# A change to a kernel

A Trainium2 kernel in Tile for eight cores. Each change is traced through the code before it is run; then its result is given, and at the end why.

## The inputs

From the reference program:

~~~python
kernel_name = 'mk_hybrid_d1_jaxref_r4_c8ff23'
~~~

The reference program's inputs, by name, type and shape, before any split over the cores:

~~~text
L0_attn_a_x: bfloat16 [2, 2048, 512]
L0_attn_a_conv_w: bfloat16 [3, 512, 384]
L0_attn_a_conv_b: bfloat16 [384]
L0_attn_a_wq: bfloat16 [128, 8, 64]
L0_attn_a_bq: bfloat16 [8, 64]
L0_attn_a_wk: bfloat16 [128, 8, 64]
L0_attn_a_bk: bfloat16 [8, 64]
L0_attn_a_wv: bfloat16 [128, 8, 64]
L0_attn_a_bv: bfloat16 [8, 64]
L0_attn_a_wo: bfloat16 [8, 64, 128]
L0_attn_a_bo: bfloat16 [128]
L0_attn_a_proj_w: bfloat16 [128, 512]
L0_attn_a_proj_b: bfloat16 [512]
L0_attn_b_Wq: bfloat16 [512, 512]
L0_attn_b_Wk: bfloat16 [512, 512]
L0_attn_b_Wv: bfloat16 [512, 512]
L0_attn_b_Wo: bfloat16 [512, 512]
L0_ffn_A: bfloat16 [8, 64, 512]
L0_ffn_B: bfloat16 [8, 512, 64]
L0_ffn_Wr: bfloat16 [8, 512]
L0_ffn_br: bfloat16 [8]
~~~

## The kernel

This version passes the check below.

~~~python
import math
from contextlib import ExitStack
import concourse.bass as bass
from concourse import mybir
BF = mybir.dt.bfloat16
F32 = mybir.dt.float32
U32 = mybir.dt.uint32
ALU = mybir.AluOpType
AF = mybir.ActivationFunctionType
AX = mybir.AxisListType.X
NCH = 4
SW = 194
def input_shard_spec():
    return {}
class Plan:
    LAG = 0.2
    def __init__(self):
        self.free = {"pe": 0.0, "act": 0.0, "dve": 0.0, "pool": 0.0}
        self.live = []
        self.now = self.end = 0.0
        self.last = self.entry = self.dry = None
    def charge(self, eng, cost):
        if self.dry is not None:
            self.dry.append(eng)
            return
        begin = max(self.now, self.free.get(eng, 0.0))
        self.free[eng] = self.end = begin + cost
    def probe(self, stream):
        first, self.dry = [], []
        for _ in stream:
            first.append(self.dry[0] if self.dry else None)
            self.dry = []
        first.append(self.dry[0] if self.dry else None)
        self.dry = None
        return first
    def start(self, at, *parts, rank=0, eng=None):
        def stream():
            for g in parts:
                self.entry.steps = None
                if callable(g):
                    g = g()
                if isinstance(g, tuple):
                    first, g = g
                    if first:
                        self.entry.steps = iter(first[1:] + [None])
                        self.entry.eng = first[0]
                    yield self.now
                if g is not None:
                    yield from g
        entry = Stream()
        entry.ready, entry.gen, entry.rank, entry.steps, entry.eng, entry.base = at, stream(), rank, None, eng, eng
        self.live.append(entry)
        return entry
    def after(self, *entries, lag=0.0):
        while any(e in self.live for e in entries):
            yield self.now + 0.3
        yield self.now + lag
    def begin(self, e):
        if e.eng is None:
            return e.ready
        if e.eng == "any":
            return max(e.ready, min(self.free["act"], self.free["dve"]))
        return max(e.ready, self.free[e.eng])
    def run(self, until=None):
        while self.live and (until is None or until in self.live):
            e = min(self.live, key=lambda e: (self.begin(e), e.rank))
            self.now = self.end = e.ready
            self.entry = e
            started = e.steps
            try:
                t = next(e.gen)
                e.ready = self.end + self.LAG if t is None else t
                if e.steps is None:
                    e.eng = e.base
                elif started is e.steps:
                    e.eng = next(e.steps, None)
            except StopIteration:
                self.live.remove(e)
class Stream:
    pass
class Metered:
    def __init__(self, plan, eng, key):
        self.plan, self.eng, self.key, self.last = plan, eng, key, None
    def __getattr__(self, name):
        f = getattr(self.eng, name)
        if name == "partition_id":
            return f
        def call(*args, **kw):
            p = self.plan
            if p.dry is not None:
                return p.charge(self.key, 0.0)
            if p.last is not self.key and p.end > p.now:
                p.now = p.end + p.LAG
            p.last = self.key
            o = args[0] if args else kw["out"]
            src = args[1] if len(args) > 1 and hasattr(args[1], "shape") else kw.get("in_", o)
            n = 1
            for d in (src if name == "tensor_reduce" else o).shape[1:]:
                n *= d
            if self.key == "pe":
                n = 128 if name == "transpose" else n
                c = max(n * 0.00048, 0.03)
            elif self.key == "act":
                c = 0.055 + 0.00084 * n
            elif self.key == "dve":
                fast = src.dtype == BF and name not in ("bn_stats", "copy_predicated")
                c = 0.07 + (0.00052 if fast else 0.00104) * n + (0.06 if n < 32 else 0.0)
            else:
                c = 0.5
            p.charge(self.key, c)
            return f(*args, **kw)
        return call
def kernel(tc, ins, outs):
    nc = tc.nc
    out = outs[0]
    plan = Plan()
    pe, act, dve, pool, sp = nc.tensor, nc.scalar, nc.vector, nc.gpsimd, nc.sync
    i = {k.replace("L0_", ""): v for k, v in ins.items()}
    x = i["attn_a_x"]
    cap = lambda *s: (slice(None),) * len(s)
    with ExitStack() as es:
        cst = es.enter_context(tc.sbuf_pool(name="cst", bufs=1))
        wk = es.enter_context(tc.sbuf_pool(name="wk", bufs=4))
        mix = es.enter_context(tc.sbuf_pool(name="mix", bufs=1))
        def T(name, shape, dt=BF):
            return cst.tile(shape, dt, name=name)
        def M(name, shape, kb, dt=BF, **kw):
            return mix.tile(shape, dt, name=name, offset=1024 * kb, **kw)
        act.preload_act_table_set("natural_log_exp_and_others")
        pid = sp.partition_id()
        b_id = pid // 4
        c_id = pid % 4
        x_all = M("x_all", [128, NCH, 512], 29)
        xv = x.rearrange("b (j c p) d -> b c p j d", j=4, c=4)[bass.ds(b_id, 1), bass.ds(c_id, 1)]
        xv = xv.rearrange("b c p j d -> (b c p) j d")
        sp.dma_start(out=x_all[:, 0:1, :], in_=xv[:, 0:1, :])
        cw = M("cw", [128, 3, 4, 384], 20)
        cwv = i["attn_a_conv_w"].rearrange("w (k p) m -> p w k m", p=128)
        for w in range(3):
            act.dma_start(out=cw[:, w], in_=cwv[:, w])
        xh = T("xh", [8, 512])
        xf = x.rearrange("b t d -> (b t) d")
        base = b_id * 2048 + c_id * 128
        sp.dma_start(out=xh[0:2, :], in_=xf[bass.ds((base + 4094) % 4096, 2), :])
        for j in range(1, NCH):
            sp.dma_start(out=xh[2 * j : 2 * j + 2, :], in_=xf[bass.ds(base + (512 * j - 2), 2), :])
        brow = T("brow", [13, 128])
        act.dma_start(out=brow[0:3, :], in_=i["attn_a_conv_b"].rearrange("(m p) -> m p", p=128))
        act.dma_start(out=brow[3:7, :], in_=i["attn_a_bq"].rearrange("(m h) k -> m (h k)", h=2))
        act.dma_start(out=brow[7:11, :], in_=i["attn_a_bv"].rearrange("(m h) k -> m (h k)", h=2))
        act.dma_start(out=brow[11:12, :], in_=i["attn_a_bo"].rearrange("(m p) -> m p", p=128))
        wqa, wka, wva = T("wqa", [128, 512]), T("wka", [128, 512]), T("wva", [128, 512])
        for t, n in ((wqa, "wq"), (wka, "wk"), (wva, "wv")):
            sp.dma_start(out=t[:], in_=i["attn_a_" + n].rearrange("d h k -> d (h k)"))
        sp.dma_start(out=x_all[:, 1:4, :], in_=xv[:, 1:4, :])
        woa = T("woa", [128, 4, 128])
        sp.dma_start(out=woa[:], in_=i["attn_a_wo"].rearrange("(m h) k o -> (h k) m o", h=2))
        pw = T("pw", [128, 512])
        sp.dma_start(out=pw[:], in_=i["attn_a_proj_w"][:, :])
        pb = T("pb", [128, 512])
        sp.dma_start(out=pb[:], in_=i["attn_a_proj_b"].rearrange("(o d) -> o d", o=1).partition_broadcast(128))
        brr = T("brr", [128, 8])
        sp.dma_start(out=brr[:], in_=i["ffn_br"].rearrange("(o d) -> o d", o=1).partition_broadcast(128))
        wr = T("wr", [8, 512])
        sp.dma_start(out=wr[:], in_=i["ffn_Wr"][:, :])
        araw = M("araw", [128, 4, 512], 16)
        sp.dma_start(out=araw[:], in_=i["ffn_A"].rearrange("(m e) r d -> (e r) m d", e=2))
        braw_in, braw = M("braw_in", [128, 8, 4, 64], 8), M("braw", [128, 4, 8, 64], 12)
        sp.dma_start(out=braw_in[:].rearrange("p e o r -> p e (o r)"), in_=i["ffn_B"].rearrange("e (p o) r -> p e (o r)", o=4))
        wqk, wqk_in = T("wqk", [128, 4, 8, 2, 64]), M("wqk_in", [128, 4, 2, 512], 0)
        sp.dma_start(out=wqk_in[:, :, 0, :], in_=i["attn_b_Wq"].rearrange("(k p) m -> p k m", p=128))
        sp.dma_start(out=wqk_in[:, :, 1, :], in_=i["attn_b_Wk"].rearrange("(k p) m -> p k m", p=128))
        wvb, wob = T("wvb", [128, 4, 512]), T("wob", [128, 4, 512])
        sp.dma_start(out=wvb[:], in_=i["attn_b_Wv"].rearrange("(k p) m -> p k m", p=128))
        sp.dma_start(out=wob[:], in_=i["attn_b_Wo"].rearrange("(k p) m -> p k m", p=128))
        idf = T("idf", [128, 128])
        dve.memset(idf[:], 0.0)
        pool.affine_select(out=idf[:], in_=idf[:], compare_op=ALU.not_equal, fill=1.0, base=0, pattern=[[-1, 128]], channel_multiplier=1)
        cmask = T("cmask", [128, 512])
        dve.memset(cmask[:], 0.0)
        pool.affine_select(out=cmask[:], in_=cmask[:], compare_op=ALU.is_ge, fill=-1e9, base=0, pattern=[[0, 4], [-1, 128]], channel_multiplier=1)
        eps, neghalf = T("eps", [128, 1], F32), T("neghalf", [128, 1], F32)
        dve.memset(neghalf[:], -0.5)
        dve.memset(eps[:], 1e-5)
        pool.tensor_copy(braw[:], braw_in[:].rearrange("p e o r -> p o e r"))
        for q in range(2):
            pool.tensor_copy(wqk[:, :, :, q, :], wqk_in[:, :, q, :].rearrange("p k (r d) -> p k r d", d=64))
        iota8 = T("iota8", [128, 8], F32)
        pool.iota(iota8[:], pattern=[[1, 8]], base=0, channel_multiplier=0, allow_small_or_imprecise_dtypes=True)
        one, fut = T("one", [128, 2, 128]), T("fut", [128, 2, 128])
        dve.memset(one[:], 1.0)
        pool.affine_select(out=fut[:], in_=one[:], compare_op=ALU.is_gt, fill=0.0, base=0, pattern=[[0, 2], [-1, 128]], channel_multiplier=1)
        hm = T("hm", [8, 8], F32)
        dve.memset(hm[:], 1.0)
        dve.memset(hm[0:2, 0:1], 0.0)
        dve.memset(hm[0:2, 4:5], 0.0)
        e_sel = T("e_sel", [128, 255])
        dve.memset(e_sel[:], 0.0)
        dve.memset(e_sel[:, 127:128], 1.0)
        send = [T(f"send{j}", [128, 8, SW]) for j in range(NCH)]
        recv = [T(f"recv{j}", [128, 8, SW]) for j in range(NCH)]
        crecv = [T(f"crecv{j}", [128, 8, 64]) for j in range(NCH)]
        orecv = [T(f"orecv{j}", [128, 8, 512]) for j in range(NCH)]
        vha = T("vha", [128, NCH, 8, 65])
        dve.memset(vha[:, :, :, 64:65], 1.0)
        for j in range(NCH):
            dve.memset(send[j][:, :, 128:SW].rearrange("p s (h v) -> p s h v", v=33)[:, :, :, 32:33], 1.0)
        xnT = M("xnT", [128, 4, NCH, 130], 33)
        x2 = [T(f"x2_{j}", [128, 512], F32) for j in range(NCH)]
        bias, biasb, bqs = T("bias", [128, 12], F32), T("biasb", [128, 12]), T("bqs", [128, 4], F32)
        pbx = M("pbx", [128, 512], 38, F32)
        AT, BS = T("AT", [128, 4, 512]), T("BS", [128, 4, 512])
        wrT = T("wrT", [128, 4, 8])
        qs = [T(f"qs{j}", [128, 512]) for j in range(NCH)]
        kp = [T(f"kp{j}", [128, 4, 512]) for j in range(NCH)]
        for j in range(NCH):
            pool.memset(kp[j][:].rearrange("p u t -> p (u t)").bitcast(U32), 0)
        shared = [t[:] for t in recv + crecv + orecv]
        cc = es.enter_context(tc.collective(replica_groups=[list(range(8))], shared_outs=shared, sems=12))
        psum = es.enter_context(tc.psum_pool(name="ps", bufs=1))
        pair = [psum.tile([128, 2, 512], F32, name=f"pair{n}") for n in range(4)]
        scr = [T(f"scr{j}", [128, 3, 1024]) for j in range(NCH)]
        tiny = [T(f"tiny{j}", [128, 256], F32) for j in range(NCH)]
        tiny_n = [0] * NCH
        def view(flat, shape, dt):
            n = 1
            for d in shape:
                n *= d
            if dt == BF and flat.dtype != BF:
                flat = flat.bitcast(BF)
            flat = flat[:, 0:n]
            if len(shape) == 1:
                return flat
            names = "abcd"[: len(shape)]
            return flat.rearrange(f"p ({' '.join(names)}) -> p {' '.join(names)}", **dict(zip(names, shape)))
        warm, late_phase = [False], [False]
        def keep_warm(bank, begin):
            if plan.dry is not None:
                return
            if not warm[0]:
                return
            n = min(int((begin - plan.free.get("pe", begin) - 0.1) / 0.131), 10)
            for _ in range(n):
                nc.tensor.matmul(bank[:, 0:256], lhsT=idf[:], rhs=cmask[:, 0:256], start=True, stop=True, skip_group_check=True)
        class Banks:
            def __init__(self, *banks, j=0):
                self.banks, self.n, self.j, self.m = banks, 0, j, 0
            def __call__(self, shape, dt=F32):
                b = self.banks[self.n % len(self.banks)]
                self.n += 1
                begin = plan.end + plan.LAG if plan.last != "pe" and plan.end > plan.now else plan.now
                keep_warm(pair[b // 2][:, b % 2, :], begin)
                return view(pair[b // 2][:, b % 2, :], shape[1:], dt)
            def sm(self, n, dt=F32):
                at = tiny_n[self.j]
                tiny_n[self.j] += n
                a = tiny[self.j][:, at : at + n]
                return a if dt == F32 else a.bitcast(dt)
            def sb(self, shape, dt=BF):
                self.m += 1
                return view(scr[self.j][:, self.m % 3, :], shape[1:], dt)
        def evac(o, i_):
            if plan.dry is not None:
                return plan.charge("any", 0.0)
            n = 1
            for d in o.shape[1:]:
                n *= d
            fast = i_.dtype == BF
            a = max(plan.free.get("act", 0), plan.now) + 0.055 + 0.00084 * n + (1.0 if late_phase[0] else 0.0)
            d = max(plan.free.get("dve", 0), plan.now) + 0.07 + (0.00052 if fast else 0.00104) * n
            (act.copy if a < d else dve.tensor_copy)(o, i_)
        pe, act, dve = Metered(plan, pe, "pe"), Metered(plan, act, "act"), Metered(plan, dve, "dve")
        mpool = Metered(plan, pool, "pool")
        def setup_bias(ps):
            tp = ps([128, 128], BF)
            pe.transpose(tp[:, 0:13], brow[:], idf[0:13, 0:13])
            dve.tensor_copy(bias[:], tp[:, 0:12])
            dve.tensor_copy(biasb[:], bias[:])
            yield
            pq = ps([128, 8])
            for m in range(4):
                pe.matmul(pq[:, m : m + 1], lhsT=wqa[:, m * 128 : (m + 1) * 128], rhs=biasb[:, 0:1], start=True, stop=True)
                pe.matmul(pq[:, 4 + m : 5 + m], lhsT=wva[:, m * 128 : (m + 1) * 128], rhs=biasb[:, 2:3], start=True, stop=True)
            yield
            dve.tensor_tensor(bqs[:], pq[:, 0:4], bias[:, 3:7], ALU.add)
            dve.tensor_scalar(bqs[:], bqs[:], 0.125, None, ALU.mult)
            dve.tensor_tensor(biasb[:, 7:11], pq[:, 4:8], bias[:, 7:11], ALU.add)
        def setup_pb(ps):
            po = ps([128, 1])
            for m in range(4):
                pe.matmul(po[:], lhsT=woa[:, m, :], rhs=biasb[:, 7 + m : 8 + m], start=(m == 0), stop=(m == 3))
            yield
            bob = ps.sb([128, 128])
            dve.tensor_scalar(bob[:], po[:].broadcast_to([128, 128]), bias[:, 11:12], None, ALU.add)
            yield
            pp = ps([128, 512])
            pe.matmul(pp[:], lhsT=bob[:], rhs=pw[:], start=True, stop=True)
            dve.tensor_tensor(pbx[:], pp[:], pb[:], ALU.add)
            for j in range(NCH):
                pool.tensor_tensor(x2[j][:], x_all[:, j, :], pbx[:], ALU.add)
        def setup_ffn(ps):
            for k2 in range(2):
                tp = ps([128, 2, 4, 128], BF)
                for k in range(2):
                    for m in range(4):
                        pe.transpose(tp[:, k, m, :], araw[:, m, (2 * k2 + k) * 128 : (2 * k2 + k + 1) * 128], idf[:])
                yield
                dve.tensor_copy(AT[:, 2 * k2 : 2 * k2 + 2, :], tp[:].rearrange("p k m n -> p k (m n)"))
            for m2 in range(2):
                tp = ps([128, 2, 4, 128], BF)
                for m in range(2):
                    for o in range(4):
                        mm = 2 * m2 + m
                        pe.transpose(tp[:, m, o, :], braw[:, o, 2 * mm : 2 * mm + 2, :].rearrange("p e r -> p (e r)"), idf[:])
                yield
                dve.tensor_copy(BS[:, 2 * m2 : 2 * m2 + 2, :].rearrange("p m (n o) -> p m o n", o=4), tp[:])
            tp = ps([128, 4, 8], BF)
            for k in range(4):
                pe.transpose(tp[:, k, :], wr[:, k * 128 : (k + 1) * 128], idf[0:8, 0:8])
            yield
            dve.tensor_copy(wrT[:], tp[:])
        def layernorm(src, ps, n=128, on_pool=False):
            st = ps.sm(6)
            mv = ps.sm(2)
            rs = ps.sm(2)
            xn = ps.sb([128, 512])
            dve.bn_stats(st[0:n], src)
            dve.bn_aggr(mv[0:n], st[0:n])
            if on_pool:
                dve.tensor_scalar(rs[0:n, 0:1], mv[0:n, 1:2], 1e-5, None, ALU.add)
            yield
            if on_pool:
                mpool.tensor_tensor(rs[0:n, 1:2], rs[0:n, 0:1], neghalf[0:n], ALU.pow)
            else:
                act.activation(rs[0:n, 0:1], mv[0:n, 1:2], AF.Ln, bias=eps[0:n], scale=1.0)
                act.activation(rs[0:n, 1:2], rs[0:n, 0:1], AF.Exp, scale=-0.5)
            yield
            dve.tensor_scalar(xn[0:n], src, mv[0:n, 0:1], rs[0:n, 1:2], ALU.subtract, ALU.mult)
            return xn
        def transpose512(src, dst, ps):
            tp = ps([128, 4, 128], BF)
            for k in range(4):
                pe.transpose(tp[:, k, :], src[:, k * 128 : (k + 1) * 128], idf[:])
            yield
            evac(dst, tp[:])
            yield
        def halo(ps):
            xn = yield from layernorm(xh[:], ps, 8)
            yield
            xm = ps.sb([128, 512])
            dpid = dve.partition_id()
            dve.tensor_scalar(xm[0:8], xn[0:8], hm[:, bass.ds(dpid, 1)], None, ALU.mult)
            tp = ps([128, 4, 8], BF)
            for k in range(4):
                pe.transpose(tp[:, k, :], xm[0:8, k * 128 : (k + 1) * 128], idf[0:8, 0:8])
            yield
            dve.tensor_copy(xnT[:, :, :, 0:2], tp[:].rearrange("p k (j t) -> p k j t", t=2))
        def stage_a_ln(j, ps):
            xn = yield from layernorm(x_all[:, j, :], ps)
            yield from transpose512(xn, xnT[:, :, j, 2:130], ps)
        def stage_a(j, ps):
            pc = ps([128, 3, 128])
            yield
            for m in range(3):
                for w in range(3):
                    for k in range(4):
                        pe.matmul(pc[:, m, :], lhsT=cw[:, w, k, m * 128 : (m + 1) * 128], rhs=xnT[:, k, j, w : w + 128], start=(w == 0 and k == 0), stop=(w == 2 and k == 3))
            yield
            qkvT = ps.sb([128, 3, 128])
            act.copy(qkvT[:], pc[:])
            qk = ps.sb([128, 8, 128])
            yield
            ph = [ps([128, 4, 128]) for q in range(2)]
            for q, wt in ((0, wqa), (1, wka)):
                for m in range(4):
                    pe.matmul(ph[q][:, m, :], lhsT=wt[:, m * 128 : (m + 1) * 128], rhs=qkvT[:, q, :], start=True, stop=True)
            yield
            dve.scalar_tensor_tensor(qk[:, 0:4, :], ph[0][:], 0.125, bqs[:].unsqueeze(2).broadcast_to([128, 4, 128]), ALU.mult, ALU.add)
            act.copy(qk[:, 4:8, :], ph[1][:])
            yield
            pv = ps([128, 512])
            pe.matmul(pv[:], lhsT=qkvT[:, 2, :], rhs=wva[:], start=True, stop=True)
            yield
            vh = vha[:, j]
            act.copy(vh[:, :, 0:64], pv[:].rearrange("p (h d) -> p h d", h=8))
            yield
            sc = [ps([128, 4, 128]) for r in range(2)]
            for r in range(2):
                pe.matmul(sc[r][:].rearrange("p m s -> p (m s)"), lhsT=idf[:], rhs=cmask[:], start=True, stop=False, skip_group_check=True)
            for m in range(4):
                for r in range(2):
                    pe.matmul(sc[r][:, m, :], lhsT=qk[64 * r : 64 * r + 64, m, :], rhs=qk[64 * r : 64 * r + 64, 4 + m, :], start=False, stop=True, skip_group_check=True)
            yield
            nm = ps.sm(8)
            p = ps.sb([128, 8, 128])
            for r in range(2):
                dve.tensor_reduce(nm[:, 4 * r : 4 * r + 4], sc[r][:], AX, ALU.max, negate=True)
            yield
            for h in range(8):
                act.activation(p[:, h, :], sc[h // 4][:, h % 4, :], AF.Exp, bias=nm[:, h : h + 1], scale=1.0)
            yield
            tp = ps([128, 8, 128], BF)
            for h in range(8):
                pe.transpose(tp[:, h, :], p[:, h, :], idf[:])
            yield
            pT = ps.sb([128, 8, 128])
            dve.tensor_copy(pT[:], tp[:])
            ctx = ps.sb([128, 4, 2, 64])
            yield
            cx = [ps([128, 4, 65]) for r in range(2)]
            for r in range(2):
                for m in range(4):
                    pe.matmul(cx[r][:, m, :], lhsT=pT[:, 4 * r + m, :], rhs=vh[:, 2 * m + r, :], start=True, stop=True, skip_group_check=True)
            yield
            for r in range(2):
                rc = ps.sm(4)
                dve.reciprocal(rc[:], cx[r][:, :, 64])
                dve.tensor_tensor(ctx[:, :, r, :], cx[r][:, :, 0:64], rc[:].unsqueeze(2).broadcast_to([128, 4, 64]), ALU.mult)
            yield
            tp = ps([128, 4, 128], BF)
            for m in range(4):
                pe.transpose(tp[:, m, :], ctx[:, m].rearrange("p r d -> p (r d)"), idf[:])
            yield
            cxT = ps.sb([128, 4, 128])
            dve.tensor_copy(cxT[:], tp[:])
            yield
            pm = ps([128, 128])
            for m in range(4):
                pe.matmul(pm[:], lhsT=woa[:, m, :], rhs=cxT[:, m, :], start=(m == 0), stop=(m == 3))
            yield
            mh = ps.sb([128, 128])
            act.copy(mh[:], pm[:])
            yield
            po = ps([128, 512])
            pe.matmul(po[:], lhsT=mh[:], rhs=pw[:], start=True, stop=True)
            yield
            dve.tensor_tensor(x2[j][:], po[:], x2[j][:], ALU.add)
            yield
        def ffn(src, dst, ps, on_pool=False):
            xn = yield from layernorm(src, ps, on_pool=on_pool)
            xT = ps.sb([128, 4, 128])
            yield from transpose512(xn, xT[:], ps)
            pl = ps([128, 8])
            for k in range(4):
                pe.matmul(pl[:], lhsT=xT[:, k, :], rhs=wrT[:, k, :], start=(k == 0), stop=(k == 3))
            lg = ps.sm(8)
            mx = ps.sm(8)
            ix = ps.sm(8, U32)
            yield
            dve.tensor_tensor(lg[:], pl[:], brr[:], ALU.add)
            ph = ps([128, 512])
            for k in range(4):
                pe.matmul(ph[:], lhsT=xT[:, k, :], rhs=AT[:, k, :], start=(k == 0), stop=(k == 3))
                if k == 1:
                    yield
            dve.max_with_indices(mx[:], ix[:], lg[:])
            sm = ps.sm(4)
            dve.tensor_copy(sm[:, 2:3], ix[:, 0:1])
            g = ps.sm(8)
            dve.tensor_scalar(g[:], iota8[:], sm[:, 2:3], None, ALU.is_equal)
            dve.tensor_scalar(sm[:, 0:1], mx[:, 0:1], -1.0, math.log(64.0), ALU.mult, ALU.add)
            ex = ps.sm(8)
            act.activation(ex[:], lg[:], AF.Exp, bias=sm[:, 0:1], scale=1.0, accum_out=sm[:, 1:2])
            yield
            hs = ps.sb([128, 8, 64])
            dve.tensor_tensor(hs[:], ph[:].rearrange("p (e r) -> p e r", e=8), g[:].unsqueeze(2).broadcast_to([128, 8, 64]), ALU.mult)
            yield
            hT = ps.sb([128, 4, 128])
            yield from transpose512(hs[:].rearrange("p e r -> p (e r)"), hT[:], ps)
            py = ps([128, 512])
            for k in range(4):
                pe.matmul(py[:], lhsT=hT[:, k, :], rhs=BS[:, k, :], start=(k == 0), stop=(k == 3))
                if k % 2:
                    yield
            dve.reciprocal(sm[:, 3:4], sm[:, 1:2])
            dve.scalar_tensor_tensor(dst, py[:], sm[:, 3:4], src, ALU.mult, ALU.add)
            yield
        def qkv(j, ps):
            xn = yield from layernorm(x2[j][:], ps)
            xT = ps.sb([128, 4, 128])
            yield from transpose512(xn, xT[:], ps)
            for r2 in range(2):
                yield
                ph = ps([128, 4, 128])
                for r in range(4):
                    for k in range(4):
                        pe.matmul(ph[:, r, :], lhsT=wqk[:, k, 4 * r2 + r].rearrange("p q d -> p (q d)"), rhs=xT[:, k, :], start=(k == 0), stop=(k == 3))
                yield
                evac(send[j][:, 4 * r2 : 4 * r2 + 4, 0:128], ph[:])
            pv = ps([128, 512])
            for k in range(4):
                pe.matmul(pv[:], lhsT=xT[:, k, :], rhs=wvb[:, k, :], start=(k == 0), stop=(k == 3))
            yield
            evac(send[j][:, :, 128:SW].rearrange("p s (h d) -> p s h d", h=2)[:, :, :, 0:32], pv[:].rearrange("p (s h d) -> p s h d", s=8, h=2))
        def exchange_qkv(j):
            n = cc.remote_dma_broadcast_einops(recv[j][:], send[j][:], remote_sem=cc.sems[j], rearrange="R p S f -> S p R f")
            cc.wait_inc(cc.sems[j], n, acquire=[recv[j][:]])
            for b in range(2):
                pool.tensor_copy(qs[j][64 * b : 64 * b + 64, :].rearrange("p (c t) -> p c t", c=4), recv[j][0:64, 4 * b : 4 * b + 4, 0:128])
                for h in range(2):
                    u = 2 * b + h
                    pool.tensor_copy(kp[j][32 * u : 32 * u + 32, u, :].rearrange("p (c t) -> p c t", c=4), recv[j][64 + 32 * h : 96 + 32 * h, 4 * b : 4 * b + 4, 0:128])
        TV = T("TV", [128, 2, 66])
        sfx = M("sfx", [128, 16, 128], 12)
        pool.memset(sfx[:], 1.0)
        pool.affine_select(out=sfx[:], in_=sfx[:], compare_op=ALU.is_gt, fill=0.0, base=0, pattern=[[-1, 16], [0, 128]], channel_multiplier=1)
        csend_all = M("csend_all", [128, NCH, 8, 64], 16)
        csend = [csend_all[:, j] for j in range(NCH)]
        osend_all = M("osend_all", [128, NCH, 512], 20)
        osend = [osend_all[:, j] for j in range(NCH)]
        ACC, MISC = 2, 3
        queue, ends, step, pairs = [], [], [0], [0]
        tiny_att = Banks(j=0)
        def scores(j, b, t):
            r = max(0, t - 4 * j)
            n = 512 - 128 * r
            s = pair[pairs[step[0] % len(pairs)]]
            step[0] += 1
            for h in range(2):
                pe.matmul(s[:, h, 0:n], lhsT=kp[t // 4][:, 2 * b + h, t % 4 * 128 : t % 4 * 128 + 128], rhs=qs[j][:, r * 128 : 512], start=True, stop=True)
            return s, r, n
        def weights(j, b, t, s, r, n):
            p = M("pt", [128, 2, 512], 0, bufs=6)
            plan.now = plan.end
            act.activation(p[:, :, 0:n], s[:, :, 0:n], AF.Exp, scale=2048.0**-0.5)
            ends.append(plan.end)
            if t >= 4 * j:
                dve.copy_predicated(p[:, :, 0:128], fut[:].bitcast(mybir.dt.uint16), one[:])
            queue.append((j, b, t, p, r))
        acc = [None]
        def values(j, b, t, p, r):
            if t == 0:
                acc[0] = Banks(ACC)([128, 4, 2, 33])
            for h in range(2):
                for q in range(r, 4):
                    pe.matmul(acc[0][:, q, h, :], lhsT=p[:, h, (q - r) * 128 : (q - r + 1) * 128], rhs=recv[t // 4][:, 4 * b + t % 4, 128 + 33 * h : 161 + 33 * h], start=(t == 0 and h == 0 and q == 0), stop=(t == 4 * j + q), skip_group_check=True)
            if t == 4 * j + 3:
                if j >= 2:
                    suffix(j, b, acc[0], False)
                    normalise(j, b, acc[0])
                else:
                    dve.tensor_copy(raw[j][b][:], acc[0])
        def suffix(j, b, a, first):
            for r in range(4):
                pe.matmul(a[:, r].rearrange("p h d -> p (h d)"), lhsT=sfx[:, 4 * j + r, :], rhs=TV[:, b, :], start=(first and r == 0), stop=True, skip_group_check=True)
        def normalise(j, b, a):
            rc = tiny_att.sm(8).rearrange("p (q h) -> p q h", h=2)
            dve.reciprocal(rc[:], a[:, :, :, 32])
            dve.tensor_tensor(csend[j][:, 4 * b : 4 * b + 4, :].rearrange("p c (h d) -> p c h d", h=2), a[:, :, :, 0:32], rc[:].unsqueeze(3).broadcast_to([128, 4, 2, 32]), ALU.mult)
        def late(j):
            for b in range(2):
                a = Banks(MISC)([128, 4, 2, 33])
                suffix(j, b, a, True)
                yield
                dve.tensor_tensor(raw[j][b][:], a[:], raw[j][b][:], ALU.add)
                normalise(j, b, raw[j][b][:])
        def attention(j, flush=False):
            for b in range(2):
                for t in range(4 * j + 4):
                    s, r, n = scores(j, b, t)
                    weights(j, b, t, s, r, n)
                    depth = len(pairs)
                    if len(queue) > depth:
                        plan.now = plan.end = max(plan.free["pe"], ends[-1 - depth] + plan.LAG)
                        if queue[0][2] > 0 or len(queue) > depth + 1 or depth < 3:
                            values(*queue.pop(0))
                            if len(queue) > depth:
                                values(*queue.pop(0))
                    yield (ends[-depth] if len(ends) >= depth else 0.0) + plan.LAG
            while flush and queue:
                plan.now = plan.end = ends[-len(queue)] + plan.LAG
                values(*queue.pop(0))
        def exchange(j):
            n = cc.remote_dma_broadcast_einops(crecv[j][:], csend[j], remote_sem=cc.sems[4 + j], rearrange="R p S f -> S p R f")
            cc.wait_inc(cc.sems[4 + j], n, acquire=[crecv[j][:]])
        def tail(j, ps, busy):
            late_phase[0] = busy
            cT = ps.sb([128, 4, 128])
            yield from transpose512(crecv[j][:].rearrange("p r f -> p (r f)"), cT[:], ps)
            po = ps([128, 512])
            for k in range(4):
                pe.matmul(po[:], lhsT=cT[:, k, :], rhs=wob[:, k, :], start=(k == 0), stop=(k == 3))
                if k % 2:
                    yield
            dve.tensor_tensor(x2[j][:], po[:], x2[j][:], ALU.add)
            yield
            yield from ffn(x2[j][:], osend[j], ps, busy)
            if plan.dry is None:
                finish(j)
        def finish(j):
            n = cc.remote_dma_broadcast_einops(orecv[j][:], osend[j], remote_sem=cc.sems[8 + j], repeat="R p f -> S p R f")
            cc.wait_inc(cc.sems[8 + j], n, acquire=[orecv[j][:]])
            ov = out.rearrange("b (j c p) d -> j p b c d", j=4, c=4)[j]
            for b in range(2):
                sp.dma_start(out=ov[:, b], in_=orecv[j][:, 4 * b : 4 * b + 4, :])
        def totals():
            ptv = Banks(MISC)([128, 2, 66])
            for t in range(16):
                pe.matmul(ptv[:], lhsT=e_sel[:, 127 - t : 255 - t], rhs=recv[t // 4][:].rearrange("p (b c) f -> p b c f", b=2)[:, :, t % 4, 128:SW], start=(t == 0), stop=(t == 15))
                if t % 8 == 7:
                    yield
            dve.tensor_copy(TV[:], ptv[:])
        def chain(j, ps):
            yield from stage_a_ln(j, ps)
            yield from stage_a(j, ps)
            yield from ffn(x2[j][:], x2[j][:], ps)
            yield from qkv(j, ps)
            if plan.dry is None:
                exchange_qkv(j)
        raw = [[M(f"raw{j}_{b}", [128, 4, 2, 33], 24 + 2 * (2 * j + b), F32) for b in range(2)] for j in range(2)]
        slots = [Banks(2 * j, 2 * j + 1, j=j) for j in range(NCH)]
        E = mybir.EngineType
        es.enter_context(tc.manual_schedule(engines={E.PE, E.Activation, E.DVE, E.Pool}))
        start, after, run = plan.start, plan.after, plan.run
        h_chain = plan.probe(chain(0, Banks(0, 1)))
        h_tail = plan.probe(tail(0, Banks(0, 1), True))
        tiny_n[0], late_phase[0] = 0, False
        c0 = start(16.0, (None, chain(0, slots[0])), rank=0)
        h0 = start(16.2, halo(slots[2]))
        s0 = start(16.5, setup_bias(slots[3]), setup_pb(slots[3]), setup_ffn(slots[3]))
        c1 = start(19.0, (None, chain(1, slots[1])), rank=1)
        c2 = start(20.0, after(h0), (None, chain(2, slots[2])), rank=2)
        c3 = start(21.0, after(s0), (None, chain(3, slots[3])), rank=3)
        start(0, after(c2), lambda: pairs.append(2))
        start(0, after(c3), lambda: pairs.append(3))
        a1 = start(30.0, after(c0, c1, c2, lag=3.5), attention(0), attention(1), rank=9, eng="pe")
        x1 = start(30.0, after(c1, c3, lag=3.5), totals())
        a2 = start(30.0, after(a1, c2, x1), attention(2), rank=9, eng="pe")
        l1 = start(30.0, after(a1, x1, lag=2.5), late(0), lambda: exchange(0), late(1), lambda: exchange(1))
        t0 = start(30.0, after(l1, lag=3.0), (h_tail, tail(0, Banks(MISC, j=0), True)))
        t1 = start(30.0, after(t0), (h_tail, tail(1, Banks(MISC, j=1), True)))
        a3 = start(30.0, after(a2, x1), attention(3, True), rank=9, eng="pe")
        x2_ = start(30.0, after(a2, lag=3.0), lambda: exchange(2))
        t2 = start(30.0, after(x2_, t1, lag=3.0), (h_tail, tail(2, Banks(MISC, j=2), True)))
        x3 = start(30.0, after(a3, lag=0.7), lambda: exchange(3))
        t3 = start(30.0, after(x3, lag=3.0), (h_tail, tail(3, Banks(4, 5, j=3), False)))
        for nm in "c0 c1 c2 c3 a1 x1 l1 a2 t0 t1 a3 t2 t3".split():
            if nm in locals():
                run(locals()[nm]); print("PLAN", nm, round(plan.now,1), {k: round(v,1) for k, v in plan.free.items()})
        run(); print("PLAN end", plan.end)
~~~

## The check

Each version is built for the chip and then run in the instruction-level simulator with its race detector on. The run must end, and the outputs must be finite and agree with the reference within bounds. A version can fail by a data race, a semaphore race, a deadlock, NaN or inf, wrong values, a read of memory that it has not written, or a refusal by the build. The simulator fills memory that was never written with NaN and refuses most reads of bytes that still belong to an earlier tile. Tile gives a tile its slot at its first write; tiles of one tag take their slots in the order in which the code first writes them, while other ready work may be reordered; a deadlock over slots is found when the kernel is built.

## Change 1, to the kernel above

~~~diff
--- before.py
+++ after.py
@@ -9,6 +9,7 @@
 AF = mybir.ActivationFunctionType
 AX = mybir.AxisListType.X
 NCH = 4
+LIMIT = 60.0
 SW = 194
 def input_shard_spec():
     return {}
@@ -125,7 +126,7 @@
         def T(name, shape, dt=BF):
             return cst.tile(shape, dt, name=name)
         def M(name, shape, kb, dt=BF, **kw):
-            return mix.tile(shape, dt, name=name, offset=1024 * kb, **kw)
+            return mix.tile(shape, dt, name=name, offset=int(1024 * kb), **kw)
         act.preload_act_table_set("natural_log_exp_and_others")
         pid = sp.partition_id()
         b_id = pid // 4
@@ -149,7 +150,7 @@
         act.dma_start(out=brow[3:7, :], in_=i["attn_a_bq"].rearrange("(m h) k -> m (h k)", h=2))
         act.dma_start(out=brow[7:11, :], in_=i["attn_a_bv"].rearrange("(m h) k -> m (h k)", h=2))
         act.dma_start(out=brow[11:12, :], in_=i["attn_a_bo"].rearrange("(m p) -> m p", p=128))
-        wqa, wka, wva = T("wqa", [128, 512]), T("wka", [128, 512]), T("wva", [128, 512])
+        wqa, wka, wva = (M("wqa" if n == 0 else "wka" if n == 1 else "wva", [128, 512], 54 + n) for n in range(3))
         for t, n in ((wqa, "wq"), (wka, "wk"), (wva, "wv")):
             sp.dma_start(out=t[:], in_=i["attn_a_" + n].rearrange("d h k -> d (h k)"))
         sp.dma_start(out=x_all[:, 1:4, :], in_=xv[:, 1:4, :])
@@ -167,7 +168,7 @@
         sp.dma_start(out=araw[:], in_=i["ffn_A"].rearrange("(m e) r d -> (e r) m d", e=2))
         braw_in, braw = M("braw_in", [128, 8, 4, 64], 8), M("braw", [128, 4, 8, 64], 12)
         sp.dma_start(out=braw_in[:].rearrange("p e o r -> p e (o r)"), in_=i["ffn_B"].rearrange("e (p o) r -> p e (o r)", o=4))
-        wqk, wqk_in = T("wqk", [128, 4, 8, 2, 64]), M("wqk_in", [128, 4, 2, 512], 0)
+        wqk, wqk_in = M("wqk", [128, 4, 8, 2, 64], 41), M("wqk_in", [128, 4, 2, 512], 0)
         sp.dma_start(out=wqk_in[:, :, 0, :], in_=i["attn_b_Wq"].rearrange("(k p) m -> p k m", p=128))
         sp.dma_start(out=wqk_in[:, :, 1, :], in_=i["attn_b_Wk"].rearrange("(k p) m -> p k m", p=128))
         wvb, wob = T("wvb", [128, 4, 512]), T("wob", [128, 4, 512])
@@ -201,17 +202,17 @@
         recv = [T(f"recv{j}", [128, 8, SW]) for j in range(NCH)]
         crecv = [T(f"crecv{j}", [128, 8, 64]) for j in range(NCH)]
         orecv = [T(f"orecv{j}", [128, 8, 512]) for j in range(NCH)]
-        vha = T("vha", [128, NCH, 8, 65])
+        vha = M("vha", [128, NCH, 8, 65], 49)
         dve.memset(vha[:, :, :, 64:65], 1.0)
         for j in range(NCH):
             dve.memset(send[j][:, :, 128:SW].rearrange("p s (h v) -> p s h v", v=33)[:, :, :, 32:33], 1.0)
         xnT = M("xnT", [128, 4, NCH, 130], 33)
         x2 = [T(f"x2_{j}", [128, 512], F32) for j in range(NCH)]
         bias, biasb, bqs = T("bias", [128, 12], F32), T("biasb", [128, 12]), T("bqs", [128, 4], F32)
-        pbx = M("pbx", [128, 512], 38, F32)
+        pbx = M("pbx", [128, 512], 37.25, F32)
         AT, BS = T("AT", [128, 4, 512]), T("BS", [128, 4, 512])
         wrT = T("wrT", [128, 4, 8])
-        qs = [T(f"qs{j}", [128, 512]) for j in range(NCH)]
+        qs = T("qs", [128, NCH, 512])
         kp = [T(f"kp{j}", [128, 4, 512]) for j in range(NCH)]
         for j in range(NCH):
             pool.memset(kp[j][:].rearrange("p u t -> p (u t)").bitcast(U32), 0)
@@ -492,14 +493,33 @@
                 pe.matmul(pv[:], lhsT=xT[:, k, :], rhs=wvb[:, k, :], start=(k == 0), stop=(k == 3))
             yield
             evac(send[j][:, :, 128:SW].rearrange("p s (h d) -> p s h d", h=2)[:, :, :, 0:32], pv[:].rearrange("p (s h d) -> p s h d", s=8, h=2))
+        nrm = T("nrm", [128, 2, 4], F32)
+        def norms(j):
+            pn = Banks(MISC)([128, 8, 4])
+            for r in range(8):
+                pe.matmul(pn[:, r, :], lhsT=sq[j][:, r, :], rhs=ind[:], start=True, stop=True, skip_group_check=True)
+            yield
+            new = nrm[:] if j == 0 else guard_s.sm(8).rearrange("p (b g) -> p b g", b=2)
+            dve.tensor_reduce(new, pn[:].rearrange("p (b c) g -> p b g c", b=2), AX, ALU.max)
+            if j > 0:
+                dve.tensor_tensor(nrm[:], nrm[:], new, ALU.max)
         def exchange_qkv(j):
             n = cc.remote_dma_broadcast_einops(recv[j][:], send[j][:], remote_sem=cc.sems[j], rearrange="R p S f -> S p R f")
             cc.wait_inc(cc.sems[j], n, acquire=[recv[j][:]])
             for b in range(2):
-                pool.tensor_copy(qs[j][64 * b : 64 * b + 64, :].rearrange("p (c t) -> p c t", c=4), recv[j][0:64, 4 * b : 4 * b + 4, 0:128])
+                pool.tensor_copy(qs[64 * b : 64 * b + 64, j, :].rearrange("p (c t) -> p c t", c=4), recv[j][0:64, 4 * b : 4 * b + 4, 0:128])
                 for h in range(2):
                     u = 2 * b + h
                     pool.tensor_copy(kp[j][32 * u : 32 * u + 32, u, :].rearrange("p (c t) -> p c t", c=4), recv[j][64 + 32 * h : 96 + 32 * h, 4 * b : 4 * b + 4, 0:128])
+            pool.tensor_tensor(sq[j], recv[j][:, :, 0:128], recv[j][:, :, 0:128], ALU.mult)
+        ACC, MISC = 2, 3
+        guard_s = Banks(j=1)
+        sq = [send[j][:, :, 0:128] for j in range(NCH)]
+        ind = T("ind", [128, 4])
+        dve.memset(ind[:], 0.0)
+        for g in range(4):
+            dve.memset(ind[32 * g : 32 * g + 32, g : g + 1], 1.0)
+        unsafe, unsafe_i = T("unsafe", [128, 1]), T("unsafe_i", [1, 1], mybir.dt.int32)
         TV = T("TV", [128, 2, 66])
         sfx = M("sfx", [128, 16, 128], 12)
         pool.memset(sfx[:], 1.0)
@@ -508,7 +528,6 @@
         csend = [csend_all[:, j] for j in range(NCH)]
         osend_all = M("osend_all", [128, NCH, 512], 20)
         osend = [osend_all[:, j] for j in range(NCH)]
-        ACC, MISC = 2, 3
         queue, ends, step, pairs = [], [], [0], [0]
         tiny_att = Banks(j=0)
         def scores(j, b, t):
@@ -517,7 +536,7 @@
             s = pair[pairs[step[0] % len(pairs)]]
             step[0] += 1
             for h in range(2):
-                pe.matmul(s[:, h, 0:n], lhsT=kp[t // 4][:, 2 * b + h, t % 4 * 128 : t % 4 * 128 + 128], rhs=qs[j][:, r * 128 : 512], start=True, stop=True)
+                pe.matmul(s[:, h, 0:n], lhsT=kp[t // 4][:, 2 * b + h, t % 4 * 128 : t % 4 * 128 + 128], rhs=qs[:, j, r * 128 : 512], start=True, stop=True)
             return s, r, n
         def weights(j, b, t, s, r, n):
             p = M("pt", [128, 2, 512], 0, bufs=6)
@@ -570,7 +589,62 @@
             while flush and queue:
                 plan.now = plan.end = ends[-len(queue)] + plan.LAG
                 values(*queue.pop(0))
+        def guard():
+            m2 = guard_s.sm(2)
+            dve.tensor_reduce(m2, nrm[:].rearrange("p b (g h) -> p g b h", g=2), mybir.AxisListType.XY, ALU.max)
+            mb = T("guard_mb", [128, 2])
+            dve.tensor_copy(mb[:], m2)
+            yield
+            pr = Banks(MISC)([128, 2, 128])
+            for g in range(2):
+                pe.matmul(pr[0:1, g, :], lhsT=mb[:, g : g + 1], rhs=idf[:], start=True, stop=True, skip_group_check=True)
+            yield
+            m1 = guard_s.sm(4)
+            dve.tensor_reduce(m1[0:1, 0:2], pr[0:1], AX, ALU.max)
+            dve.tensor_tensor(m1[0:1, 2:3], m1[0:1, 0:1], m1[0:1, 1:2], ALU.mult)
+            dve.tensor_scalar(m1[0:1, 3:4], m1[0:1, 2:3], LIMIT * LIMIT * 2048.0, None, ALU.is_le)
+            bad = T("guard_bad", [1, 1])
+            dve.tensor_scalar(bad[:], m1[0:1, 3:4], -1.0, 1.0, ALU.mult, ALU.add)
+            dve.tensor_copy(unsafe_i[:], bad[:])
+            yield
+            pu = Banks(MISC)([128, 1])
+            pe.matmul(pu[:], lhsT=ones[:], rhs=bad[:], start=True, stop=True)
+            yield
+            dve.tensor_copy(unsafe[:], pu[:])
+        def merge(j):
+            for b in range(2):
+                o = csend[j][:, 4 * b : 4 * b + 4, :]
+                dve.copy_predicated(o, unsafe[:].bitcast(mybir.dt.uint16).unsqueeze(2).broadcast_to([128, 4, 64]), slow[:, 4 * j : 4 * j + 4, b, :])
+        def guarded():
+            flag = nc.values_load(unsafe_i[0:1, 0:1], min_val=0, max_val=1)
+            scale = 2048.0**-0.5
+            with tc.If(flag > 0):
+                nc.vector.memset(step1[:], 1.0)
+                nc.gpsimd.affine_select(out=step1[:], in_=step1[:], compare_op=ALU.is_ge, fill=0.0, base=1920, pattern=[[-1, 3968]], channel_multiplier=1)
+                with tc.For_i(0, 16, 1) as tile:
+                    for u in range(4):
+                        b, h = u // 2, u % 2
+                        for j in range(NCH):
+                            ps = pair[0 if j < 2 else 2][:, j % 2, :]
+                            nc.tensor.matmul(ps, lhsT=qs[:].rearrange("p j t -> p (j t)")[:, bass.ds(tile * 128, 128)], rhs=kp[j][:, u, :], start=True, stop=True)
+                            nc.vector.tensor_tensor(sl_s[:, j * 512 : (j + 1) * 512], ps, step1[:, bass.ds(tile * -128 + (1920 + 512 * j), 512)], ALU.mult)
+                        nc.vector.tensor_reduce(sl_m[:, 0:1], sl_s[:], AX, ALU.max, negate=True)
+                        nc.vector.tensor_scalar(sl_m[:, 1:2], sl_m[:, 0:1], scale, None, ALU.mult)
+                        nc.scalar.activation(sl_p[:], sl_s[:], AF.Exp, bias=sl_m[:, 1:2], scale=scale)
+                        for g in range(2):
+                            pt = view(pair[3][:, g, :], (8, 128), BF)
+                            for t in range(8):
+                                nc.tensor.transpose(pt[:, t, :], sl_p[:, (8 * g + t) * 128 : (8 * g + t + 1) * 128], idf[:])
+                            nc.vector.tensor_copy(sl_t[:, 8 * g : 8 * g + 8, :], pt)
+                        po = pair[1][:, 1, 0:33]
+                        for t in range(16):
+                            nc.tensor.matmul(po, lhsT=sl_t[:, t, :], rhs=recv[t // 4][:, 4 * b + t % 4, 128 + 33 * h : 161 + 33 * h], start=(t == 0), stop=(t == 15))
+                        nc.vector.reciprocal(sl_m[:, 2:3], po[:, 32:33])
+                        nc.vector.tensor_scalar(slow[:, bass.ds(tile, 1), b, 32 * h : 32 * h + 32], po[:, 0:32].unsqueeze(1), sl_m[:, 2:3], None, ALU.mult)
+        def clear_slow():
+            pool.memset(slow[:].rearrange("p t b d -> p (t b d)").bitcast(U32), 0)
         def exchange(j):
+            merge(j)
             n = cc.remote_dma_broadcast_einops(crecv[j][:], csend[j], remote_sem=cc.sems[4 + j], rearrange="R p S f -> S p R f")
             cc.wait_inc(cc.sems[4 + j], n, acquire=[crecv[j][:]])
         def tail(j, ps, busy):
@@ -607,8 +681,13 @@
             yield from qkv(j, ps)
             if plan.dry is None:
                 exchange_qkv(j)
-        raw = [[M(f"raw{j}_{b}", [128, 4, 2, 33], 24 + 2 * (2 * j + b), F32) for b in range(2)] for j in range(2)]
+        ones = T("ones", [1, 128])
+        dve.memset(ones[:], 1.0)
+        step1 = M("step1", [128, 3968], 41)
+        sl_s, sl_p, sl_t, sl_m = M("sl_s", [128, 2048], 49, F32), M("sl_p", [128, 2048], 29), M("sl_t", [128, 16, 128], 33), T("sl_m", [128, 4], F32)
+        raw = [[M(f"raw{j}_{b}", [128, 4, 2, 33], 24 + 1.25 * (2 * j + b), F32) for b in range(2)] for j in range(2)]
         slots = [Banks(2 * j, 2 * j + 1, j=j) for j in range(NCH)]
+        slow = M("slow", [128, 16, 2, 64], 37.25)
         E = mybir.EngineType
         es.enter_context(tc.manual_schedule(engines={E.PE, E.Activation, E.DVE, E.Pool}))
         start, after, run = plan.start, plan.after, plan.run
@@ -624,7 +703,7 @@
         start(0, after(c2), lambda: pairs.append(2))
         start(0, after(c3), lambda: pairs.append(3))
         a1 = start(30.0, after(c0, c1, c2, lag=3.5), attention(0), attention(1), rank=9, eng="pe")
-        x1 = start(30.0, after(c1, c3, lag=3.5), totals())
+        x1 = start(30.0, after(c1, c3, lag=3.5), clear_slow, totals(), norms(0), norms(1), norms(2), norms(3), guard(), guarded)
         a2 = start(30.0, after(a1, c2, x1), attention(2), rank=9, eng="pe")
         l1 = start(30.0, after(a1, x1, lag=2.5), late(0), lambda: exchange(0), late(1), lambda: exchange(1))
         t0 = start(30.0, after(l1, lag=3.0), (h_tail, tail(0, Banks(MISC, j=0), True)))
~~~

### Trace

1. Hunks in order.
- `LIMIT = 60.0`; `int(1024 * kb)` so that fractional KiB offsets are allowed.
- `wqa`, `wka`, `wva` move from `cst` to `mix` at 54, 55, 56 KiB; `wqk` moves to 41; `vha` to 49; `pbx` from 38 to 37.25.
- `qs` becomes one tile `[128, NCH, 512]`; its writer and its reader change index.
- New `norms(j)`, `nrm`, `sq` (a view of `send[j]`), `ind`, `unsafe`, `unsafe_i`; `exchange_qkv` gains a Pool multiply into `sq[j]`.
- `ACC, MISC` move up.
- New `guard`, `merge`, `guarded` (an If holding a For_i), `clear_slow`; `exchange` begins with `merge(j)`.
- New `ones`, `step1` (41), `sl_s` (49), `sl_p` (29), `sl_t` (33), `sl_m`, `slow` (37.25); `raw` is packed at a pitch of 1.25 KiB.
- `x1` runs `clear_slow`, `totals`, four `norms`, `guard`, `guarded`.

2. Setup layout of `mix`, in bytes per partition. `x_all` at 29 KiB is 4*512*2 = 4096, ending at 33. `xnT` is 4*4*130*2 = 4160, so 33792 to 37952. `pbx` starts at 38144 and is 2048 long, ending at 40192. `wqk` is 4*8*2*64*2 = 8192, 41984 to 50176. `vha` is 4*8*65*2 = 4160, 50176 to 54336. `wqa` starts at 55296 and `wva` ends at 58368. Nothing in the setup set overlaps.

3. Late layout. Each `raw` is 4*2*33*4 = 1056 bytes and the pitch is 1280; the last starts at 28416 and ends at 29472, below `sl_p` at 29696. `sl_p` is 4096, to 33792. `sl_t` is 16*128*2 = 4096, 33792 to 37888. `slow` is 16*2*64*2 = 4096, 38144 to 42240. `step1` is 3968*2 = 7936, 41984 to 49920. `sl_s` is 2048*4 = 8192, 50176 to 58368. So `slow` and `step1` share bytes 41984 to 42240, that is 256 bytes per partition. Are their lives disjoint?

4. Order of accesses, from `x1`: `clear_slow` runs first, `pool.memset(slow[:]...)`. That is the first write of `slow`, so `slow` takes its place then. Then come totals, norms and guard. In `guarded`, `nc.vector.memset(step1[:], 1.0)` is the first write of `step1`. After that the loop writes `slow[:, bass.ds(tile, 1), b, ...]` while still reading `step1[:, bass.ds(tile * -128 + ...)]`. After the If, `merge(j)` reads `slow[:, 4 * j : 4 * j + 4, b, :]` for j = 0 to 3. The lives are nested: `slow` opens before `step1` and is last read after it.

5. Consequence. `step1` can get its bytes only once `slow` is released, and the release depends on all accessors of `slow`, including the loop's `tensor_scalar` and the `copy_predicated` of `merge(3)`. Those stand behind `step1`'s memset: the loop write is inside the same If, and the merges are later on DVE, whose order `tc.manual_schedule(engines={E.PE, E.Activation, E.DVE, E.Pool})` fixes. The memset waits for a release that lies after itself. A flag of zero at run time does not help, since placement is settled when the kernel is built.

6. Could the tile take an overlapping place without waiting? The passing code reuses `mix` bytes the same way, for example `sfx` at 12 over `braw`, but there the old tile has no later access. With no wait, `step1`'s memset would take bytes of a live `slow`, and the loop, which writes `slow` while still reading `step1`, would then read bytes of `step1` owned by another tile. That alternative is a failure too when the If is taken or ownership is tracked statically.

7. Do the other reuses close? `slow` over `wqk` (41984 to 42240) and `pbx`: `wqk` is last read in `qkv`, emitted before `x1`, which waits on `c1, c3`. `c2` is not named there, but `totals` already needs `recv[2]`, so a late `c2` would have upset the passing code as well; start times 20 and 21 with ranks 2 and 3 make it finish before `c3` in the plan, most likely. `sl_s` over `vha` and `wqa`, `sl_p` over `x_all` and `sl_t` over `xnT` all meet tiles dead after the chains. These close.

8. Mask extent: at `tile` = 15, j = 0 the offset is -1920 + 1920 = 0; at `tile` = 0, j = 3 it is 3456, and 3456 + 512 = 3968, the exact width. Bounds close.

9. `sq[j]`: Pool reads `recv[j][:, :, 0:128]` and writes the columns of `send[j]` just sent. Columns 128 to 193 stay, and `recv` is untouched, so `totals` and `values` keep their data. The write-after-read against the outgoing DMA is Tile's dependency to hold. `ind` is written whole by the memset, then in blocks starting at 0, 32, 64, 96.

10. `guard`: `pr[0:1, g, :]` is 1 partition by 128 columns and only `pr[0:1]` is read. `m1[0:1, 0:4]` is written before each read. `bad` is [1, 1], `ones` is [1, 128], and `pu` is [128, 1], so `unsafe` is filled. Pool touches no PSUM, as the Trainium skill's PSUM page requires; the `affine_select` and memsets are on SBUF. `tiny[1]` use: 30 + 8 + 8 + 44 for the chain, 54 for the tail, 30 for the guard, 174 of 256. Closes.

11. PSUM inside the If: `pair[0]`, `pair[2]`, `pair[3]` and bank 1 of `pair[1]`; the live accumulator is bank 2, which is `pair[1][:, 0]`, so it is not overwritten. Scores are emitted with their exponential, so no score tile straddles the If. Closes.

12. Space: `cst` comes to about 144 KB and `mix` ends at 58368, about 202 KB in all against about 213 KB, so there is room.

13. Weighing. The certain fault is the 256-byte overlap of `slow` (to 42240) with `step1` (from 41984), whose lives nest. It is met when slots are assigned: `step1` waits for `slow`, whose last accesses stand behind `step1`. A deadlock at build is forecast; a refused read of another tile's bytes is the lesser alternative.

Verdict before the run: it deadlocks (chance of passing: 10 in 100).

### Result

The version deadlocked.

~~~text
concourse.bass_interp.DeadlockException: Deadlock detected!
Tile step1_260 (needed by I-1511, InstMemset from kernel.py::622) is waiting for a slot of tag 'offset=41984 bytes=7936 bufs=1 align_bytes=32' of pool 'mix' (bufs=1); live tiles on the bytes of that tag's free slots: slow_269.
If tiles on the same bytes must be live at the same time, give one of them other bytes, for example with offset= or a larger ring window.
Core 0, ins I-1512, InstTensorScalarAffineSelect from kernel.py::623 deadlocked waiting for instruction I-1511, InstMemset from kernel.py::622 to complete in instruction I-1512
Core 0, ins I-1513, BassTileLoopBlock from kernel.py::624 deadlocked waiting for instruction I-1512, InstTensorScalarAffineSelect from kernel.py::623 to complete in instruction I-1513
Core 0, ins I-1513, BassTileLoopBlock from kernel.py::624 deadlocked waiting for instruction I-1511, InstMemset from kernel.py::622 to start in instruction I-1513
Core 0, ins I-2726, BassTileRelease from test.py::544 deadlocked waiting for instruction I-1575, InstTensorTensor from kernel.py::630 to complete in instruction I-2726
Core 0, ins I-2726, BassTileRelease from test.py::544 deadlocked waiting for instruction I-1671, InstTensorTensor from kernel.py::630 to complete in instruction I-2726
Core 0, ins I-2726, BassTi
~~~

## Trying a fix

Steps 3 to 5 found this fault: `step1_260`, needed at byte 41984, waits for `slow_269`, whose bytes run to 42240. The message is cut after that. A repair must separate those 256 bytes; moving `step1` alone suffices, into the gap before `sl_s` at 50176.

~~~diff
--- before.py
+++ after.py
@@ -684,5 +684,5 @@
         ones = T("ones", [1, 128])
         dve.memset(ones[:], 1.0)
-        step1 = M("step1", [128, 3968], 41)
+        step1 = M("step1", [128, 3968], 41.25)
         sl_s, sl_p, sl_t, sl_m = M("sl_s", [128, 2048], 49, F32), M("sl_p", [128, 2048], 29), M("sl_t", [128, 16, 128], 33), T("sl_m", [128, 4], F32)
         raw = [[M(f"raw{j}_{b}", [128, 4, 2, 33], 24 + 1.25 * (2 * j + b), F32) for b in range(2)] for j in range(2)]
~~~

At 41.25 KiB `step1` covers 42240 to 50176: it starts where `slow` ends and ends where `sl_s` starts, with no byte shared and 32-byte alignment kept. It still lies only over `wqk`, dead after the chains. The pool does not grow. The remaining risk is a second fault behind the build deadlock, in the If, its loop or the new writes into `send`; none shows in the code. Chance of passing: 85 in 100.

The patched version passed the check.

The run confirms that moving `step1` by 256 bytes is enough in the simulator; the patched version was not run on a chip. The patch cures the fault for the check: `slow` and `step1` share no byte, no order is added, and no part of the change is given up. The result does not show whether the arm under `flag > 0` ran, so the arm's values are not proven. No other printed offset needs mending.

## Why change 1 failed

The rule is Tile's: of tiles placed by offset that overlap, the first writes keep program order, and each waits for the last use of the tiles written earlier on its bytes. Such a reuse closes only if none of those uses has to come after the new tile's first write. Before the change neither tile existed, and a reuse such as `sfx` over `braw` closed: the last reads of `braw`, in `setup_ffn`, come after `pool.memset(sfx[:], 1.0)` in the code but need nothing from `sfx`.

On a chip. The build stops while the instructions are being ordered, so no program exists and nothing reaches a chip.

The trace in hindsight. The forecast of the trace was right. Steps 3 to 5 decided it. Step 6 errs in "there the old tile has no later access": `setup_ffn` issues its transposes of `braw` after the memset of `sfx`. Step 7 gives the overlap of `slow` with `wqk` rightly but omits that `step1` also lies over `wqk`, from 41984 to 49920 in the failing version; `wqk` is dead by then, so that pair closes too. Step 7 also rested on a guess, "most likely", for `c2` finishing before `c3`; the patched version keeps the starts and waits of `x1` and passes, so in the simulator the reuse closes, though a pass does not show in which order `c2` and `c3` finish. Step 6's alternative, a place taken without waiting, did not occur: Tile waited.

To carry over. When tiles are given fixed byte offsets, add up start and end for every tile, and for each overlap check that no access of the tile that is first written earlier has to come after the first write of the other; the order of the first writes counts, not that of the lines that create the tiles.
